# A change to a kernel

A Trainium2 kernel in Tile. Each change is traced through the code before it is run; then its result is given, and at the end why.

## The inputs

From the reference program:

~~~python
kernel_name = 'mk_conv_seq_d4_conv_nchw192_85d34d'
~~~

The reference program's inputs, by name, type and shape:

~~~text
x: float32 [4, 192, 56, 56]
L0_conv_bn_gamma: float32 [192]
L0_conv_bn_beta: float32 [192]
L0_conv_qkv_w: float32 [576, 192]
L0_conv_qkv_b: float32 [576]
L0_conv_dm_w: float32 [49, 64, 7, 7]
L0_conv_dm_b: float32 [49]
L0_conv_rel_bias: float32 [49, 6]
L0_conv_proj_w: float32 [192, 192]
L0_conv_proj_b: float32 [192]
L0_conv_c1_w: float32 [768, 192]
L0_conv_c1_b: float32 [768]
L0_conv_c2_w: float32 [192, 768]
L0_conv_c2_b: float32 [192]
L1_conv_wg1: float32 [32, 192]
L1_conv_bn2_g: float32 [32]
L1_conv_bn2_b: float32 [32]
L1_conv_bn2_m: float32 [32]
L1_conv_bn2_v: float32 [32]
L1_conv_wg2: float32 [32, 32]
L1_conv_bg2: float32 [32]
L1_conv_beta: float32 [1]
L1_conv_w1d: float32 [192, 192, 3]
L1_conv_b1d: float32 [192]
L1_conv_bn1_g: float32 [192]
L1_conv_bn1_b: float32 [192]
L1_conv_bn1_m: float32 [192]
L1_conv_bn1_v: float32 [192]
L2_conv_n1g: float32 [192]
L2_conv_n1b: float32 [192]
L2_conv_qkv_w: float32 [576, 192]
L2_conv_qkv_b: float32 [576]
L2_conv_temp: float32 [6, 1, 1]
L2_conv_rpb: float32 [225, 6]
L2_conv_proj_w: float32 [192, 192]
L2_conv_proj_b: float32 [192]
L2_conv_hft_w: float32 [192, 1, 3, 3]
L2_conv_hft_b: float32 [192]
L2_conv_n2g: float32 [192]
L2_conv_n2b: float32 [192]
L2_conv_fc1_w: float32 [768, 192]
L2_conv_fc1_b: float32 [768]
L2_conv_sgn_g: float32 [384]
L2_conv_sgn_b: float32 [384]
L2_conv_sg_w: float32 [384, 1, 3, 3]
L2_conv_sg_b: float32 [384]
L2_conv_fc2_w: float32 [192, 384]
L2_conv_fc2_b: float32 [192]
L3_conv_ln_w: float32 [192]
L3_conv_ln_b: float32 [192]
L3_conv_in_proj_w: float32 [384, 192]
L3_conv_conv_w: float32 [192, 1, 3, 3]
L3_conv_conv_b: float32 [192]
L3_conv_x_proj_w: float32 [4, 20, 192]
L3_conv_dt_proj_w: float32 [4, 192, 12]
L3_conv_dt_proj_b: float32 [4, 192]
L3_conv_A_log: float32 [4, 192, 4]
L3_conv_Ds: float32 [4, 192]
L3_conv_out_norm_w: float32 [192]
L3_conv_out_norm_b: float32 [192]
L3_conv_out_proj_w: float32 [192, 192]
~~~

## The kernel

This version passes the check below. Parts that the changes do not touch are left out, as marked.

~~~python
from contextlib import ExitStack
import numpy as np
import concourse.bacc as bacc
import concourse.bass as bass
import concourse.tile as tile
from concourse import mybir
from concourse.bass_utils import run_bass_kernel_spmd
from concourse.masks import make_identity
F32 = mybir.dt.float32
AF = mybir.ActivationFunctionType
ALU = mybir.AluOpType
AX = mybir.AxisListType
PSUM = bass.MemoryType.PSUM
DRAM = bass.MemoryType.DRAM
B, C, H, W = 4, 192, 56, 56
HW = H * W
HALF = 96
CH = 448
NCHUNK = HW // CH
EPS = 1e-5
HEADS, HD, WIN = 6, 32, 7
# ... lines 22 to 26 left out
WS, STRIDE, PADW = 8, 6, 62
NS, DTR, SCH = 4, 12, 784
NSC = HW // SCH
class Pack:
    def __init__(self, p):
        self.p, self.parts, self.at, self.n = p, [], {}, 0
# ... lines 33 to 37 left out
        self.at[name] = (self.n, a.shape)
# ... lines 39 to 64 left out
def pack_layer01(i):
# ... lines 66 to 88 left out
    conv = np.zeros((2, 64, 4, WIN, 2, K49), np.float32)
# ... lines 90 to 114 left out
def pack_layer2(i):
# ... lines 116 to 132 left out
    bias = g("rpb")[idx]
    p128.add("bias", np.tile(bias.transpose(0, 2, 1), (2, 1, 1)))
# ... lines 135 to 147 left out
    for at in (0, 32):
# ... lines 149 to 161 left out
    tiles = {}
# ... lines 163 to 168 left out
def pixels(ap):
    return ap.rearrange("(h p) n -> p h n", p=HALF)
def bcast(ap, axis, n):
    a = ap.unsqueeze(axis)
    shape = list(a.shape)
    shape[axis] = n
    return a.to_broadcast(shape)
def rows2(ap, w=W):
    return ap.rearrange("p (y x) -> p y x", x=w)
class Norm:
    def __init__(self, nc, pool, parts, groups):
# ... lines 180 to 182 left out
        self.eps = pool.tile([parts, 1], F32, name=f"eps_{parts}_{groups}")
        nc.vector.memset(self.eps, EPS)
    def __call__(self, work, psum, tag, src, out):
# ... lines 186 to 189 left out
        mean = psum.tile([P, CH], F32, name="ln_mean", tag=tag)
# ... lines 191 to 195 left out
        sq = work.tile([P, G, CH], F32, name="ln_sq", tag="ln_sq")
        nc.scalar.activation(sq, xc, AF.Square)
        var = psum.tile([P, CH], F32, name="ln_var", tag=tag)
        for k in range(G):
            nc.tensor.matmul(var, self.ones, sq[:, k], start=(k == 0), stop=(k == G - 1))
        rstd = work.tile([P, CH], F32, name="ln_rstd", tag="ln_rstd")
        nc.scalar.activation(rstd, var, AF.Sqrt, bias=self.eps)
# ... lines 203 to 205 left out
def dwconv3(nc, dst, pad, w, b):
    for t in range(9):
        src = pad[:, t // 3 : t // 3 + H, t % 3 : t % 3 + W]
# ... lines 209 to 218 left out
def layers01(tc, x_in, packs, aps, dst):
    nc = tc.nc
    with ExitStack() as ctx:
        const = ctx.enter_context(tc.tile_pool(name="a_const", bufs=1))
        dram = ctx.enter_context(tc.tile_pool(name="a_dram", bufs=1, space=DRAM))
# ... lines 224 to 228 left out
        with tc.tile_pool(name="a_stat", bufs=2) as sp:
# ... lines 230 to 255 left out
        with tc.tile_pool(name="a_ps0", bufs=1, space=PSUM) as ps0, tc.tile_pool(name="a_sb0", bufs=1) as sb0:
# ... lines 257 to 271 left out
            pv = ps0.tile([112, C], F32, name="pv")
            for h in range(2):
                nc.tensor.matmul(pv, bnr[:, h], w["a96.wv"][:, h], start=(h == 0), stop=(h == 1))
            nc.vector.tensor_add(v_bias, v_bias, pv)
# ... lines 276 to 298 left out
        with tc.tile_pool(name="a_zero", bufs=1) as zp:
# ... lines 300 to 304 left out
        xp = ctx.enter_context(tc.tile_pool(name="a_x", bufs=2))
        p1 = ctx.enter_context(tc.tile_pool(name="a_1", bufs=1))
        p2 = ctx.enter_context(tc.tile_pool(name="a_2", bufs=2))
        ps_conv = ctx.enter_context(tc.tile_pool(name="a_psc", bufs=2, space=PSUM))
        ps_t = ctx.enter_context(tc.tile_pool(name="a_pst", bufs=2, space=PSUM))
        ps_mm = ctx.enter_context(tc.tile_pool(name="a_psm", bufs=2, space=PSUM))
        ps_acc = ctx.enter_context(tc.tile_pool(name="a_psa", bufs=2, space=PSUM))
# ... lines 312 to 314 left out
        def begin(b):
            x = xp.tile([HALF, 2, HW], F32, name="x")
            nc.sync.dma_start(x, pixels(x_in[b]))
            xr = x.rearrange("p h (a y x) -> p h a y x", a=2, x=W)
            for c in range(7):
                xpc = p2.tile([HALF, 2, 4, 2, W], F32, name="xpc", tag="xpc")
                for h in range(2):
                    nc.scalar.copy(xpc[:, h].rearrange("p i a x -> p a i x"), xr[:, h, :, 4 * c : 4 * c + 4, :])
                vt = p2.tile([112, NG, 4, 64], F32, name="vt", tag="vt")
                for j in range(2):
                    pv = ps_mm.tile([112, 2, C], F32, name="pv", tag="mm")
                    for i in range(2):
                        for h in range(2):
                            nc.tensor.matmul(
                                pv[:, i],
                                xpc[:, h, 2 * j + i].rearrange("p a x -> p (a x)"),
                                w["a96.wv"][:, h],
                                start=(h == 0),
                                stop=(h == 1),
                            )
                    nc.vector.tensor_add(
                        vt[:, :, 2 * j : 2 * j + 2, :].rearrange("p g i c -> p i g c"),
                        pv.rearrange("p i (g c) -> p i g c", c=64),
                        bcast(v_bias, 1, 2).rearrange("p i (g c) -> p i g c", c=64),
                    )
                for a in range(2):
                    y0 = 3 + 28 * a + 4 * c
                    nc.sync.dma_start(
                        vmem[b % 2][:, 3 : 3 + W, y0 : y0 + 4, :].rearrange("g x y c -> x g (y c)"),
                        vt[56 * a : 56 * a + 56].rearrange("p g i c -> p g (i c)"),
                    )
            return x
        def logits(x, hd, attn, rsum, slot):
            q = qk_in[hd % 2]
            xr = x.rearrange("p h (i r x) -> p h i r x", r=2, x=W)
            for c in range(4):
                pq = ps_mm.tile([128, 7, W], F32, name="pqk", tag="mm")
# ... lines 352 to 360 left out
                for r in range(2):
                    i0 = 7 * c + 2 - r
                    s = slice(64 * r, 64 * r + 64)
                    nc.scalar.activation(
                        q[s, i0 : i0 + 7, 3 : 3 + W],
                        pq[s],
                        AF.Identity,
                        bias=qk_bias[s, hd : hd + 1],
                        scale=qk_scale[s],
                    )
            s98 = p2.tile([98, 14, 2, W], F32, name="s98", tag="s98")
            for c in range(4):
                pc = ps_conv.tile([98, 7, W], F32, name="pc")
                for m in range(4):
                    for dx in range(WIN):
                        t = m * WIN + dx
                        nc.tensor.matmul(
                            pc,
                            w["a128.conv"][:, t, :],
# ... lines 380 to 383 left out
                y0 = 7 * (c % 2)
                nc.scalar.activation(
                    s98[:, y0 : y0 + 7, c // 2, :], pc, AF.Identity, bias=rel_bias[:, hd : hd + 1]
                )
            for y0, n in ((0, 5), (5, 5), (10, 4)):
                pt = ps_t.tile([112, 5, 98], F32, name="pt")
                for i in range(n):
                    nc.tensor.transpose(
                        pt[:, i, :], s98[:, y0 + i].rearrange("p a x -> p (a x)"), ident[:98, :98]
                    )
                v = pt[:, :n, :].rearrange("p i (r k) -> p (i r) k", k=K49)
                mx = p2.tile([112, 10], F32, name="mx", tag="mx")
                nc.vector.tensor_reduce(mx[:, : 2 * n], v, AX.X, ALU.max)
                nc.vector.tensor_sub(attn[:, slot, 2 * y0 : 2 * (y0 + n), :], v, bcast(mx[:, : 2 * n], 2, K49))
            nc.scalar.activation(attn[:, slot], attn[:, slot], AF.Exp)
            nc.vector.tensor_reduce(rsum[:, slot], attn[:, slot], AX.X, ALU.add)
            nc.vector.reciprocal(rsum[:, slot], rsum[:, slot])
        def aggregate(b, g, attn, o, dxs):
            og = o[:, :, 64 * g : 64 * g + 64].rearrange("p y (h c) -> p y h c", c=HD)
            for dx in dxs:
# ... lines 404 to 409 left out
                for dy in range(WIN):
                    k = dy * WIN + dx
                    vv = v[:, dy : dy + 28, :].rearrange("p y (h c) -> p y h c", c=HD)
                    wt = bcast(attn[:, :, :, k].rearrange("p h y -> p y h"), 3, HD)
# ... lines 414 to 419 left out
        def normalize(g, rsum, o):
            og = o[:, :, 64 * g : 64 * g + 64].rearrange("p y (h c) -> p y h c", c=HD)
            nc.vector.tensor_mul(og, og, bcast(rsum.rearrange("p h y -> p y h"), 3, HD))
        def mlp(x, o):
            xr = x.rearrange("p h (a n) -> p h a n", a=2)
            for c in range(7):
                px = slice(4 * c * W, 4 * (c + 1) * W)
                ot = p2.tile([HALF, 2, 2, 4, W], F32, name="ot", tag="xpc")
                for h in range(2):
                    pt = ps_mm.tile([HALF, 4, 2, W], F32, name="pot", tag="mm")
                    for i in range(4):
                        nc.tensor.transpose(
                            pt[:, i].rearrange("p a x -> p (a x)"),
# ... lines 433 to 435 left out
                    nc.scalar.copy(ot[:, h].rearrange("p a i x -> p i a x"), pt)
                for h in range(2):
                    pp = ps_mm.tile([HALF, 2, CH // 2], F32, name="pp", tag="mm")
                    for k in range(2):
                        nc.tensor.matmul(
                            pp,
# ... lines 442 to 446 left out
                    nc.vector.scalar_tensor_tensor(
                        xr[:, h, :, px], pp, w["a96.proj_b"][:, h : h + 1], xr[:, h, :, px], ALU.add, ALU.add
                    )
                acc = [ps_acc.tile([HALF, 2, CH // 2], F32, name="pacc", tag="acc") for _ in range(2)]
                for m in range(6):
                    ph = ps_mm.tile([128, 2, CH // 2], F32, name="ph", tag="mm")
                    for k in range(2):
                        nc.tensor.matmul(
                            ph,
                            w["a96.c1T"][:, k, 128 * m : 128 * m + 128],
                            xr[:, k, :, px],
# ... lines 458 to 460 left out
                    hm = p2.tile([128, 2, CH // 2], F32, name="hm", tag="hm")
                    nc.scalar.activation(hm, ph, AF.Gelu, bias=w["a128.c1_b"][:, m : m + 1])
# ... lines 463 to 470 left out
                for h in range(2):
                    nc.vector.scalar_tensor_tensor(
                        xr[:, h, :, px], acc[h], w["a96.c2_b"][:, h : h + 1], xr[:, h, :, px], ALU.add, ALU.add
                    )
        def filters(x):
            gs = p1.tile([32, NCHUNK], F32, name="gs")
            for c in range(NCHUNK):
                pg = ps_mm.tile([32, CH], F32, name="pg", tag="mm")
                for h in range(2):
                    nc.tensor.matmul(
                        pg, w["a96.wg1T"][:, h], x[:, h, c * CH : (c + 1) * CH], start=(h == 0), stop=(h == 1)
                    )
                junk = p2.tile([32, CH], F32, name="junk", tag="hm")
                nc.scalar.activation(junk, pg, AF.Relu, bias=t2, scale=s2, accum_out=gs[:, c : c + 1])
# ... lines 485 to 487 left out
            px = ps_mm.tile([32, 1], F32, name="pxg", tag="mm")
            nc.tensor.matmul(px, w["a32.wg2T"], xg, start=True, stop=True)
            xt = p1.tile([32, 1], F32, name="xt")
            nc.scalar.activation(xt, px, AF.Tanh, bias=w["a32.bg2"])
# ... lines 492 to 494 left out
            psum_s = ps_mm.tile([32, 1], F32, name="pxs", tag="mm")
# ... lines 496 to 503 left out
            plo = ps_mm.tile([HALF, 32], F32, name="plo", tag="mm")
# ... lines 505 to 507 left out
            phi = ps_mm.tile([HALF, 32], F32, name="phi", tag="mm")
# ... lines 509 to 511 left out
            for h in range(2):
# ... lines 513 to 518 left out
                mm = p1.tile([HALF, 1], F32, name="m_max", tag="m_max")
                nc.vector.tensor_reduce(mm, mr, AX.X, ALU.max)
                nc.vector.scalar_tensor_tensor(m, mr, mm, m, ALU.is_equal, ALU.mult)
                pt = ps_mm.tile([32, HALF], F32, name="p_oh", tag="mm")
                nc.tensor.transpose(pt, m, ident[:HALF, :HALF])
                mt = p1.tile([32, HALF], F32, name="m_t", tag="m_t")
                nc.vector.tensor_copy(mt, pt)
                pf = ps_mm.tile([HALF, DCT * DCT], F32, name="p_f", tag="mm")
                nc.tensor.matmul(pf, mt, w["a32.basis"], start=True, stop=True)
                nc.vector.tensor_copy(filt[:, h], pf)
        def gate(b, x):
            yv = p1.tile([HALF, 2], F32, name="yv")
            for h in range(2):
                r1 = p1.tile([HALF, H * DCT], F32, name="pool_x")
                nc.vector.tensor_reduce(r1, x[:, h].rearrange("p (n i) -> p n i", i=H // DCT), AX.X, ALU.add)
                r2 = p1.tile([HALF, DCT * DCT], F32, name="pool_y")
                nc.vector.tensor_reduce(
                    r2.rearrange("p (a b) -> p a b", b=DCT),
                    r1.rearrange("p (a i b) -> p a b i", i=H // DCT, b=DCT),
# ... lines 538 to 544 left out
            py = ps_mm.tile([HALF, 2], F32, name="py", tag="mm")
# ... lines 546 to 557 left out
            for h in range(2):
                nc.scalar.activation(x[:, h], x[:, h], AF.Copy, scale=sc[:, h : h + 1])
            nc.sync.dma_start(pixels(dst[b]), x)
        units = [(b, g) for b in range(B) for g in range(NG)]
        xs, tiles = {}, {}
        def prepare(u, slot):
            b, g = units[u]
            if slot == 0:
                if g == 0:
                    xs[b] = begin(b)
# ... lines 568 to 575 left out
        for u, (b, g) in enumerate(units):
            if g == 0:
                o = p1.tile([112, 28, C], F32, name="o", tag="o")
            attn, rsum = tiles.pop(u)
# ... lines 580 to 586 left out
            if g == NG - 1:
                x = xs.pop(b)
# ... lines 589 to 592 left out
def strided(ap, step, n):
    return bass.AP(ap.tensor, ap.offset, [list(ap.ap[0]), [step, n]] + [list(d) for d in ap.ap[1:]])
def layer2(tc, src, packs, aps, dst):
    nc = tc.nc
    with ExitStack() as ctx:
        const = ctx.enter_context(tc.tile_pool(name="b_const", bufs=1))
# ... lines 599 to 605 left out
        with tc.tile_pool(name="b_ps0", bufs=1, space=PSUM) as ps0:
# ... lines 607 to 631 left out
        pp = ctx.enter_context(tc.tile_pool(name="b_p", bufs=1))
        for b in range(B):
            p = pp.tile([HALF, 2, HW], F32, name="p", tag="p")
            with ExitStack() as stage:
                l2_attention(nc, tc, stage, w, ident, ones, norm, src[b], p)
            with ExitStack() as stage:
                l2_mlp(nc, tc, stage, w, norm, norm_z, src[b], p, dst[b])
def l2_attention(nc, tc, stage, w, ident, ones, norm, src, p):
    p1 = stage.enter_context(tc.tile_pool(name="b_a1", bufs=1))
    p2 = stage.enter_context(tc.tile_pool(name="b_a2", bufs=2))
    ps = stage.enter_context(tc.tile_pool(name="b_aps", bufs=3, space=PSUM))
    ps1 = stage.enter_context(tc.tile_pool(name="b_aps1", bufs=1, space=PSUM))
    xn = p1.tile([97, 2, PADW, PADW], F32, name="xn")
    for k in range(2):
        nc.gpsimd.memset(xn[:, k], 0.0)
    nc.gpsimd.memset(xn[HALF:97, 0, 3 : 3 + H, 3 : 3 + W], 1.0)
# ... lines 648 to 650 left out
    for c in range(NCHUNK):
        xl = p2.tile([HALF, 2, 8, W], F32, name="xl", tag="xl")
        nc.sync.dma_start(xl.rearrange("p h y x -> p h (y x)"), pixels(src)[:, :, c * CH : (c + 1) * CH])
        norm(p2, ps, "mm", xl, xn[:HALF, :, 3 + 8 * c : 11 + 8 * c, 3 : 3 + W])
    def project(quads):
        nq = len(quads)
        xw = p2.tile([97, 2, 2, 4, 64], F32, name="xw", tag="xw")
        at = 0
        while at < nq:
            wy, t = divmod(quads[at], 5)
            n = min(nq - at, 5 - t)
            for k in range(2):
                for g in range(2):
                    y, x = STRIDE * (wy + 5 * g), STRIDE * 2 * t
                    nc.gpsimd.tensor_copy(
                        xw[:, k, g, 2 * at : 2 * (at + n)].rearrange("p w (y x) -> p w y x", x=WS),
                        strided(xn[:, k, y : y + WS, x : x + WS], STRIDE, 2 * n),
                    )
            at += n
        q, kk = (p2.tile([HALF, 2, 2, 4, 64], F32, name=n, tag=n) for n in ("q", "k"))
        for h in range(2):
            for wn, t in (("wq", q), ("wk", kk)):
                pq = ps.tile([HALF, 2, 4, 64], F32, name="pq", tag="mm")
# ... lines 674 to 682 left out
                if wn == "wq":
                    nc.scalar.activation(
                        t[:, h, :, : 2 * nq], pq[:, :, : 2 * nq], AF.Copy, scale=w["b96.temp"][:, h : h + 1]
                    )
                else:
                    nc.scalar.copy(t[:, h, :, : 2 * nq], pq[:, :, : 2 * nq])
        v = p2.tile([128, 2, 2, C], F32, name="v", tag="v")
        for i in range(nq):
            pv = ps.tile([128, 2, C], F32, name="pv", tag="mm")
            for g in range(2):
                for k in range(2):
                    r = 97 - k
                    nc.tensor.matmul(
                        pv[:, g],
# ... lines 697 to 701 left out
            nc.vector.tensor_copy(v[:, i], pv)
        return q, kk, v
    def softmax(nq, q, kk, h):
        s = ps1.tile([128, 3, 512], F32, name="s", tag="s")
        for hd in range(3):
            c = slice(32 * hd, 32 * hd + 32)
# ... lines 708 to 718 left out
        nc.vector.tensor_add(
            ev,
            s[:, :, : 128 * nq].rearrange("p h (i j) -> p h i j", j=64),
            bcast(w["b128.bias"][:, 3 * h : 3 * h + 3], 2, 2 * nq),
# ... lines 723 to 725 left out
        nc.vector.tensor_sub(ev, ev, bcast(mx[:, :, : 2 * nq], 3, 64))
        nc.scalar.activation(ev, ev, AF.Exp)
        return e
    def values(quads, v, e, h):
        nq = len(quads)
        et = p2.tile([128, 2, 3, 128], F32, name="et", tag="et")
        for i in range(nq):
            pt = ps.tile([128, 3, 128], F32, name="pt", tag="mm")
            for hd in range(3):
                nc.tensor.transpose(
                    pt[:, hd], e[:, hd, 2 * i : 2 * i + 2].rearrange("p w j -> p (w j)"), ident
                )
            nc.scalar.copy(et[:, i], pt)
        for wx in range(2):
            r = slice(64 * wx, 64 * wx + 64)
            os = ps1.tile([HALF, 2, 2, 2, 64], F32, name=f"os{wx}", tag=f"os{wx}")
            for hd in range(3):
                c = slice(32 * hd, 32 * hd + 32)
# ... lines 744 to 761 left out
    before = None
    for q0 in range(0, 25, 2):
        quads = list(range(q0, min(q0 + 2, 25)))
        q, kk, v = project(quads)
        for h in range(2):
            e = softmax(len(quads), q, kk, h)
            if before is not None:
# ... lines 769 to 771 left out
    for h in range(2):
        o, s = (acc[:, h, j, 3 : 3 + H, 3 : 3 + W] for j in range(2))
        nc.vector.reciprocal(s, s)
        nc.vector.tensor_mul(o, o, s)
    for c in range(NCHUNK):
        for h in range(2):
            po = ps.tile([HALF, 8, W], F32, name="po", tag="mm")
            for k in range(2):
                nc.tensor.matmul(
                    po,
# ... lines 782 to 786 left out
            nc.scalar.activation(
                rows2(p[:, h, c * CH : (c + 1) * CH]), po, AF.Identity, bias=w["b96.proj_b"][:, h : h + 1]
            )
def l2_mlp(nc, tc, stage, w, norm, norm_z, src, p, dst):
    p1 = stage.enter_context(tc.tile_pool(name="b_m1", bufs=1))
    p2 = stage.enter_context(tc.tile_pool(name="b_m2", bufs=2))
    ps = stage.enter_context(tc.tile_pool(name="b_mps", bufs=6, space=PSUM))
    F = W + 2
    def chunk(c):
        return slice(c * CH, (c + 1) * CH)
# ... lines 797 to 806 left out
    def add_up(t, u, n):
        m = n // 2
        uv = bcast(u.rearrange("p (y x) -> p y x", x=m), 3, 2)
        for r in range(2):
            v = t.rearrange("p (y r x s) -> p y r x s", r=2, x=m, s=2)[:, :, r]
            nc.vector.tensor_add(v, v, uv)
# ... lines 813 to 819 left out
    pad = p1.tile([HALF, 2, F, F], F32, name="pad", tag="pad")
    sv = s2.rearrange("p (h y x) -> p h y x", h=2, x=W // 2)
    for h in range(2):
        zero_border(nc, pad[:, h])
        pv = p[:, h].rearrange("p (y r x s) -> p y r x s", r=2, x=W // 2, s=2)
        for r in range(2):
            nc.vector.tensor_sub(
                pad[:, h, 1 + r : 1 + H : 2, 1 : 1 + W].rearrange("p y (x s) -> p y x s", s=2),
                pv[:, :, r],
                bcast(sv[:, h], 3, 2),
            )
    gate = p1.tile([HALF, 2, HW], F32, name="gate", tag="big")
    for h in range(2):
        dwconv3(nc, rows2(gate[:, h]), pad[:, h], w["b96.hft_w"][:, h], w["b96.hft_b"][:, h : h + 1])
        nc.scalar.activation(gate[:, h], gate[:, h], AF.Sigmoid)
        nc.vector.tensor_mul(p[:, h], p[:, h], gate[:, h])
    xn = p1.tile([HALF, 2, HW], F32, name="xn2", tag="pad")
    for c in range(NCHUNK):
        xl = p2.tile([HALF, 2, CH], F32, name="xl2", tag="xl2")
        nc.sync.dma_start(xl, pixels(src)[:, :, chunk(c)])
        nc.gpsimd.tensor_add(p[:, :, chunk(c)], p[:, :, chunk(c)], xl)
        norm(p2, ps, "mm", p[:, :, chunk(c)], xn[:, :, chunk(c)])
    def fc1(m, c):
        pz = ps.tile([128, CH], F32, name="pz", tag="mm")
        for k in range(2):
            nc.tensor.matmul(
                pz,
                w["b96.fc1T"][:, k, 128 * m : 128 * m + 128],
                xn[:, k, chunk(c)],
# ... lines 849 to 851 left out
        return pz
# ... lines 853 to 855 left out
    for c in range(NCHUNK):
        for m in range(3):
            nc.scalar.activation(
                z2[:, m, 1 + 8 * c : 9 + 8 * c, 1 : 1 + W],
                rows2(fc1(3 + m, c)),
                AF.Gelu,
                bias=w["b128.fc1_b"][:, 3 + m : 4 + m],
            )
    for c in range(NCHUNK):
        zc = z2[:, :, 1 + 8 * c : 9 + 8 * c, 1 : 1 + W]
        norm_z(p2, ps, "mm", zc, zc)
        for m in range(3):
            nc.scalar.activation(
                zc[:, m],
                zc[:, m],
                AF.Identity,
                bias=w["b128.sgn_b"][:, m : m + 1],
                scale=w["b128.sgn_g"][:, m : m + 1],
            )
    g = p1.tile([128, 3, HW], F32, name="g", tag="big")
    for m in range(3):
        dwconv3(nc, rows2(g[:, m]), z2[:, m], w["b128.sg_w"][:, m], w["b128.sg_b"][:, m : m + 1])
    for c in range(NCHUNK):
        z1 = p2.tile([128, 3, CH], F32, name="z1", tag="ln_xc")
        for m in range(3):
            nc.scalar.activation(z1[:, m], fc1(m, c), AF.Gelu, bias=w["b128.fc1_b"][:, m : m + 1])
        nc.gpsimd.tensor_mul(z1, z1, g[:, :, chunk(c)])
        out = p2.tile([HALF, 2, CH], F32, name="out2", tag="xl2")
        for h in range(2):
            po = ps.tile([HALF, CH], F32, name="po2", tag="mm")
            for m in range(3):
                nc.tensor.matmul(
                    po, w["b128.fc2T"][:, m, HALF * h : HALF * h + HALF], z1[:, m], start=(m == 0), stop=(m == 2)
                )
            nc.vector.scalar_tensor_tensor(
                out[:, h], po, w["b96.fc2_b"][:, h : h + 1], p[:, h, chunk(c)], ALU.add, ALU.add
            )
        nc.sync.dma_start(pixels(dst)[:, :, chunk(c)], out)
def layer3(tc, src, packs, aps, dst):
    nc = tc.nc
    with ExitStack() as ctx:
        const = ctx.enter_context(tc.tile_pool(name="c_const", bufs=1))
        dram = ctx.enter_context(tc.tile_pool(name="c_dram", bufs=1, space=DRAM))
        w = load_packs(nc, const, packs, aps)
        inT = w["c96.inT"]
        in_b = const.tile([HALF, 4], F32, name="in_b")
        with tc.tile_pool(name="c_ps0", bufs=1, space=PSUM) as ps0:
            pb = ps0.tile([HALF, 4], F32, name="pb")
            for m in range(4):
                for k in range(2):
                    nc.tensor.matmul(
                        pb[:, m : m + 1],
                        inT[:, k, HALF * m : HALF * m + HALF],
                        w["c96.ln_b"][:, k : k + 1],
                        start=(k == 0),
                        stop=(k == 1),
                    )
            nc.vector.tensor_copy(in_b, pb)
        for k in range(2):
            nc.vector.tensor_scalar_mul(inT[:, k], inT[:, k], w["c96.ln_w"][:, k : k + 1])
        a_neg = const.tile([128, 4, 6], F32, name="a_neg")
        nc.scalar.activation(a_neg, w["c128.A_log"], AF.Exp)
        nc.vector.tensor_scalar_mul(a_neg, a_neg, -1.0)
        d_sum = const.tile([HALF, 2], F32, name="d_sum")
        nc.vector.tensor_reduce(d_sum, w["c96.Ds"], AX.X, ALU.add)
        ones = const.tile([HALF, HALF], F32, name="c_ones")
        nc.vector.memset(ones, 1.0 / C)
        eps = const.tile([HALF, 1], F32, name="c_eps")
        nc.vector.memset(eps, EPS)
        ident = const.tile([HALF, HALF], F32, name="c_ident")
        make_identity(nc, ident)
        diag = const.tile([HALF, 2, 9, HALF], F32, name="diag")
        for h in range(2):
            for t in range(9):
                nc.vector.tensor_scalar_mul(diag[:, h, t], ident, w["c96.conv_w"][:, h, t : t + 1])
        per = ctx.enter_context(tc.tile_pool(name="c_per", bufs=1))
        p2 = ctx.enter_context(tc.tile_pool(name="c_2", bufs=2))
        ps = ctx.enter_context(tc.tile_pool(name="c_ps", bufs=4, space=PSUM))
# ... lines 934 to 941 stand in the diff
        last = per.tile([128, 2, 6], F32, name="last")
        prods = [[dram.tile([40, HW], F32, name=f"prod{b}_{o}") for o in range(2)] for b in range(B)]
# ... lines 944 to 1071 stand in the diff
            for s in range(2)
            for o in range(2)
            for c in (range(NSC) if s == 0 else reversed(range(NSC)))
        ]
        loaded, sized = {}, {}
        def load(t):
            b, o, s, c = steps[t]
            px = slice(c * SCH, (c + 1) * SCH)
            m = prods[b][o]
            dr = p2.tile([64, SCH], F32, name="dr", tag="dr")
            for h in range(2):
                nc.sync.dma_start(dr[32 * h : 32 * h + DTR], m[20 * s : 20 * s + DTR, px])
            bc = []
            for i in range(2):
                r = 20 * s + DTR + NS * i
                v = p2.tile([128, SCH], F32, name=f"bc{i}", tag=f"bc{i}")
                nc.sync.dma_start(v, bcast(m[r : r + NS, px], 1, 32))
                bc.append(v)
            loaded[t] = (dr, *bc)
        def sizes(t):
            b, o, s, c = steps[t]
            px = slice(c * SCH, (c + 1) * SCH)
            dr, b_, c_ = loaded.pop(t)
            dts, dus = [], []
            k = o + 2 * s
            for h in range(2):
                dts.append(p2.tile([HALF, SCH], F32, name=f"dt{h}", tag=f"dt{h}"))
                dus.append(p2.tile([HALF, SCH], F32, name=f"du{h}", tag=f"du{h}"))
            for a in range(2):
                cols = slice(a * SC2, (a + 1) * SC2)
                pds = [ps.tile([HALF, SC2], F32, name="pd", tag="mm") for h in range(2)]
                for h in range(2):
                    nc.tensor.matmul(
                        pds[h],
                        w["c128.dtw"][32 * h : 32 * h + DTR, k, HALF * h : HALF * h + HALF],
                        dr[32 * h : 32 * h + DTR, cols],
                        start=True,
                        stop=True,
                    )
                for h in range(2):
                    nc.scalar.activation(dts[h][:, cols], pds[h], AF.Softplus, bias=w["c96.dt_b"][:, h, k : k + 1])
            exp_set()
            sized[t] = (dts, dus, b_, c_)
            def mul(h):
                u = us[b % 2]
                if o == 0:
                    nc.vector.tensor_mul(dus[h], dts[h], u[:, h, px])
                else:
                    uv = u[:, h].rearrange("p (y x) -> p x y", x=W)[:, px.start // H : px.stop // H]
                    nc.vector.tensor_mul(rows2(dus[h], H), rows2(dts[h], H), uv)
            return mul
        groups = [(t, h, j) for t in range(len(steps)) for h in range(2) for j in range(3)]
        reps = {}
        def rep(tiles, key, pool, tag):
            t, h, j = key
            r = slice(32 * j, 32 * j + 32)
            pr = pool.tile([128, 1024], F32, name=tag, tag=tag)
            for lo, hi in ((0, 512), (512, SCH)):
                yield nc.tensor.matmul(
                    pr[:, lo:hi], w["c96.rep"][r], tiles[h][r, lo:hi], start=True, stop=True
                )
            reps[tag, key] = pr[:, :SCH]
        def repeat(i):
            parts = []
            if i >= 0:
                parts.append(rep(sized[groups[i][0]][1], groups[i], ps_u, "rep_u"))
            if i + AHEAD < len(groups):
                key = groups[i + AHEAD]
                parts.append(rep(sized[key[0]][0], key, ps_d, "rep_d"))
            for _ in range(3):
                for p in parts:
                    next(p, None)
            if i + AHEAD < len(groups):
                t, h, j = key
                b, o, s, c = steps[t]
                da = p2.tile([128, SCH], F32, name="da", tag="da", bufs=AHEAD + 1)
                g = 3 * h + j
                k = o + 2 * s
                nc.scalar.activation(da, reps.pop(("rep_d", key)), AF.Exp, scale=a_neg[:, k, g : g + 1])
                reps["da", key] = da
        def add_y(t, h, hs):
            b, o, s, c = steps[t]
            px = slice(c * SCH, (c + 1) * SCH)
            u = us[b % 2]
            for a in range(2):
                py = ps.tile([HALF, SC2], F32, name="py", tag="mm")
                cols = slice(a * SC2, (a + 1) * SC2)
                for j in range(3):
                    nc.tensor.matmul(
                        py[32 * j : 32 * j + 32], w["c128.sum"], hs[j][:, cols], start=True, stop=True
                    )
                pa = slice(px.start + a * SC2, px.start + (a + 1) * SC2)
                if o == 0 and s == 0:
                    nc.vector.scalar_tensor_tensor(
                        y[:, h, pa], u[:, h, pa], d_sum[:, h : h + 1], py, ALU.mult, ALU.add
                    )
                elif o == 0:
                    nc.vector.tensor_add(y[:, h, pa], y[:, h, pa], py)
                else:
                    yv = y[:, h].rearrange("p (y x) -> p x y", x=W)[:, pa.start // H : pa.stop // H]
                    nc.vector.tensor_add(yv, yv, rows2(py, H))
        def run(gen, n=None):
            while n is None or n > 0:
                if next(gen, gen) is gen:
                    return
                if n is not None:
# ... lines 1178 to 1184 stand in the diff
                mul(h)
# ... lines 1186 to 1199 stand in the diff
                    load(t + 1)
                if (h, j) == (0, 2) and t + 1 < len(steps):
                    mul = sizes(t + 1)
                dts, dus, b_, c_ = sized[t]
                repeat(i)
# ... lines 1205 to 1212 stand in the diff
                head = c == (NSC - 1 if s else 0)
                nc.vector.tensor_tensor_scan(st[:, r], da[:, r], st[:, r], 0.0 if head else l0, ALU.mult, ALU.add)
                nc.gpsimd.tensor_copy(l1, st[:, 0:1] if s else st[:, SCH - 1 : SCH])
                nc.gpsimd.tensor_mul(st, st, c_)
                hs.append(st)
                if j == 2:
                    waiting.append((i + 2, t, h, hs))
                    hs = []
                while waiting and waiting[0][0] <= i:
                    add_y(*waiting.pop(0)[1:])
# ... lines 1223 to 1238 stand in the diff
        return nc.dram_tensor(name, shape, F32, kind="ExternalInput").ap()
    x = dram_in("x", [B, C, HW])
    aps = [{n: dram_in(n, [p.p, p.n]) for n, p in layer.items()} for layer in packs]
    aps[0].update({n: dram_in(n, list(a.shape)) for n, a in extra.items()})
    out = nc.dram_tensor("out", [B, C, HW], F32, kind="ExternalOutput").ap()
    with tile.TileContext(nc) as tc:
        with tc.tile_pool(name="between", bufs=1, space=DRAM) as dram:
            x1 = [dram.tile([C, HW], F32, name=f"x1_{b}") for b in range(B)]
            x2 = [dram.tile([C, HW], F32, name=f"x2_{b}") for b in range(B)]
            layers01(tc, [x[b] for b in range(B)], packs[0], aps[0], x1)
            layer2(tc, x1, packs[1], aps[1], x2)
            layer3(tc, x2, packs[2], aps[2], [out[b] for b in range(B)])
    return nc
def kernel(**inputs):
    x = np.asarray(inputs["x"])
    layer01, extra = pack_layer01(inputs)
    packs = [layer01, pack_layer2(inputs), pack_layer3(inputs)]
    arrays = {"x": np.ascontiguousarray(x.reshape(B, C, HW)), **extra}
    for layer in packs:
        arrays.update({n: p.array() for n, p in layer.items()})
    nc = build(packs, extra)
    res = run_bass_kernel_spmd(nc, [arrays], core_ids=[0])
    return np.asarray(res.results[0]["out"]).reshape(B, C, H, W)
~~~

## The check

Each version is built for the chip and then run in the instruction-level simulator with its race detector on. The run must end, and the outputs must be finite and agree with the reference within bounds. A version can fail by a data race, a semaphore race, a deadlock, NaN or inf, wrong values, a read of memory that it has not written, or a refusal by the build. The simulator fills memory that was never written with NaN and refuses most reads of bytes that still belong to an earlier tile. Tile gives a tile its slot at its first write; tiles of one tag take their slots in the order in which the code first writes them, while other ready work may be reordered; a deadlock over slots is found when the kernel is built.

## Change 1, to the kernel above

~~~diff
--- before.py
+++ after.py
@@ -934,8 +934,6 @@
         ps_u = ctx.enter_context(tc.tile_pool(name="c_psu", bufs=1, space=PSUM))
         ps_d = ctx.enter_context(tc.tile_pool(name="c_psd", bufs=1, space=PSUM))
         SC2 = SCH // 2
-        R7 = 7
-        CP = R7 * W
         AHEAD = 2
         us = [per.tile([HALF, 2, HW], F32, name=f"u{i}") for i in range(2)]
         y = per.tile([HALF, 2, HW], F32, name="y")
@@ -944,128 +942,151 @@
         zmem = [dram.tile([C, HW], F32, name=f"zmem{b}") for b in range(B)]
         def exp_set():
             nc.scalar.preload_act_table_set("natural_log_exp_and_others")
-        def layer_norm(x, out, n):
-            mean = ps.tile([HALF, 512], F32, name="ln_mean", tag="mm")[:, :n]
+        def layer_norm(x, out):
+            mean = ps.tile([HALF, CH], F32, name="ln_mean", tag="mm")
             for k in range(2):
                 nc.tensor.matmul(mean, ones, x[:, k], start=(k == 0), stop=(k == 1))
             nc.vector.tensor_sub(out, x, bcast(mean, 1, 2))
-            sq = p2.tile([HALF, 2, 504], F32, name="ln_sq", tag="sq", bufs=1)[:, :, :n]
+            sq = p2.tile([HALF, 2, CH], F32, name="ln_sq", tag="sq")
             nc.scalar.activation(sq, out, AF.Square)
             yield
-            var = ps.tile([HALF, 512], F32, name="ln_var", tag="mm")[:, :n]
+            var = ps.tile([HALF, CH], F32, name="ln_var", tag="mm")
             for k in range(2):
                 nc.tensor.matmul(var, ones, sq[:, k], start=(k == 0), stop=(k == 1))
-            rstd = p2.tile([HALF, 504], F32, name="ln_rstd", tag="rstd", bufs=1)[:, :n]
-            nc.scalar.activation(rstd, var, AF.Ln, bias=eps)
-            nc.scalar.activation(rstd, rstd, AF.Exp, scale=-0.5)
-            nc.vector.tensor_mul(out, out, bcast(rstd, 1, 2))
-        def begin(b):
+            nc.scalar.activation(var, var, AF.Ln, bias=eps)
+            nc.scalar.activation(var, var, AF.Exp, scale=-0.5)
+            nc.vector.tensor_mul(out, out, bcast(var, 1, 2))
+            yield
+        pads = {}
+        def begin(b, c):
             u = us[b % 2]
-            for c in range(H // R7):
-                y0, y1 = max(R7 * c - 1, 0), min(R7 * c + R7 + 1, H)
-                n = (y1 - y0) * W
-                at = y0 - (R7 * c - 1)
-                xl = p2.tile([HALF, 2, 504], F32, name="xl", tag="xl")[:, :, :n]
-                nc.sync.dma_start(xl, pixels(src[b])[:, :, y0 * W : y1 * W])
-                pad = p2.tile([HALF, 2, R7 + 2, W + 2], F32, name="pad3", tag="pad", bufs=1)
-                nc.gpsimd.memset(pad[:, :, :, 0 : W + 2 : W + 1], 0.0)
-                if c == 0:
-                    nc.gpsimd.memset(pad[:, :, 0], 0.0)
-                if y1 == H:
-                    nc.gpsimd.memset(pad[:, :, R7 + 1], 0.0)
+            xl = p2.tile([HALF, 2, CH], F32, name="xl", tag="xl")
+            nc.sync.dma_start(xl, pixels(src[b])[:, :, c * CH : (c + 1) * CH])
+            pad = p2.tile([HALF, 2, 11, W + 2], F32, name="pad3", tag="pad")
+            pads[b, c] = pad
+            nc.gpsimd.memset(pad[:, :, :, 0 : W + 2 : W + 1], 0.0)
+            if c == 0:
+                nc.gpsimd.memset(pad[:, :, 1], 0.0)
+            else:
+                nc.gpsimd.tensor_copy(pad[:, :, 0:2, 1 : 1 + W], pads.pop((b, c - 1))[:, :, 8:10, 1 : 1 + W])
+            if c == NCHUNK - 1:
+                nc.gpsimd.memset(pad[:, :, 10], 0.0)
+            yield
+            xn = p2.tile([HALF, 2, CH], F32, name="xn3", tag="xn")
+            yield from layer_norm(xl, xn)
+            for m in range(2):
+                px = ps.tile([HALF, CH], F32, name="px", tag="mm")
+                for k in range(2):
+                    nc.tensor.matmul(
+                        px, inT[:, k, HALF * m : HALF * m + HALF], xn[:, k], start=(k == 0), stop=(k == 1)
+                    )
+                nc.scalar.activation(
+                    pad[:, m, 2:10, 1 : 1 + W], rows2(px), AF.Identity, bias=in_b[:, m : m + 1]
+                )
                 yield
-                xn = p2.tile([HALF, 2, 504], F32, name="xn3", tag="xn")[:, :, :n]
-                yield from layer_norm(xl, xn, n)
+            y0, y1 = max(8 * c - 1, 0), 8 * c + (8 if c == NCHUNK - 1 else 7)
+            n = y1 - y0
+            at = y0 - (8 * c - 1)
+            px = slice(y0 * W, y1 * W)
+            zt = p2.tile([HALF, 2, CH], F32, name="zt", tag="zt", bufs=1)
+            pz, pc = [], []
+            for h in range(2):
+                pz.append(ps.tile([HALF, CH], F32, name="pz3", tag="mm"))
+                for k in range(2):
+                    nc.tensor.matmul(
+                        pz[h],
+                        inT[:, k, HALF * (2 + h) : HALF * (3 + h)],
+                        xn[:, k],
+                        start=(k == 0),
+                        stop=(k == 1),
+                    )
+                nc.scalar.activation(zt[:, h], pz[h], AF.Identity, bias=in_b[:, 2 + h : 3 + h])
                 yield
-                for m in range(2):
-                    px = ps.tile([HALF, 512], F32, name="px", tag="mm")[:, :n]
-                    for k in range(2):
-                        nc.tensor.matmul(
-                            px, inT[:, k, HALF * m : HALF * m + HALF], xn[:, k], start=(k == 0), stop=(k == 1)
-                        )
-                    nc.scalar.activation(
-                        pad[:, m, at : at + y1 - y0, 1 : 1 + W], rows2(px), AF.Identity, bias=in_b[:, m : m + 1]
-                    )
+            for h in range(2):
+                pc.append(ps.tile([HALF, 512], F32, name="pconv", tag="mm"))
+                pv = rows2(pc[h][:, : n * W])
+                for t in range(9):
+                    nc.tensor.matmul(
+                        pv,
+                        diag[:, h, t],
+                        pad[:, h, at + t // 3 : at + t // 3 + n, t % 3 : t % 3 + W],
+                        start=(t == 0),
+                        stop=(t == 8),
+                    )
+                    if t % 3 == 2 and t < 8:
+                        yield
+                if h == 0:
+                    yield
+            for h in range(2):
+                nc.scalar.activation(
+                    u[:, h, px], pc[h][:, : n * W], AF.Silu, bias=w["c96.conv_b"][:, h : h + 1]
+                )
+            nc.scalar.activation(zt, zt, AF.Silu)
+            exp_set()
+            yield
+            nc.sync.dma_start(pixels(zmem[b])[:, :, c * CH : (c + 1) * CH], zt)
+            yield from product(b, 0, px, u[:, :, px])
+        def begin_columns(b, c):
+            uv = us[b % 2].rearrange("p h (y x) -> p h x y", x=W)[:, :, 8 * c : 8 * c + 8]
+            yield from product(b, 1, slice(c * CH, (c + 1) * CH), uv)
+        def product(b, o, px, u):
+            n = px.stop - px.start
+            pp = ps.tile([40, 512], F32, name="pxp", tag="mm")[:, :n]
+            for k in range(2):
+                nc.tensor.matmul(pp, w["c96.xpT"][:, k, o], u[:, k], start=(k == 0), stop=(k == 1))
+            t = p2.tile([40, 512], F32, name="pt", tag="pt")[:, :n]
+            nc.scalar.copy(t, pp)
+            yield
+            nc.sync.dma_start(prods[b][o][:, px], t)
+        def final(b, c):
+            px = slice(c * CH, (c + 1) * CH)
+            xl = p2.tile([HALF, 2, CH], F32, name="xl3", tag="xl")
+            nc.sync.dma_start(xl, pixels(src[b])[:, :, px])
+            sz = p2.tile([HALF, 2, CH], F32, name="sz", tag="sz", bufs=1)
+            nc.sync.dma_start(sz, pixels(zmem[b])[:, :, px])
+            yn = p2.tile([HALF, 2, CH], F32, name="yn", tag="xn")
+            yield from layer_norm(y[:, :, px], yn)
+            for h in range(2):
+                nc.scalar.activation(
+                    yn[:, h],
+                    yn[:, h],
+                    AF.Identity,
+                    bias=w["c96.out_norm_b"][:, h : h + 1],
+                    scale=w["c96.out_norm_w"][:, h : h + 1],
+                )
+            nc.gpsimd.tensor_mul(yn, yn, sz)
+            yield
+            for h in range(2):
+                po = ps.tile([HALF, CH], F32, name="po", tag="mm")
+                for k in range(2):
+                    nc.tensor.matmul(
+                        po,
+                        w["c96.outT"][:, k, HALF * h : HALF * h + HALF],
+                        yn[:, k],
+                        start=(k == 0),
+                        stop=(k == 1),
+                    )
+                nc.vector.tensor_add(xl[:, h], xl[:, h], po)
                 yield
-                zo = (R7 * c - y0) * W
-                zt = p2.tile([HALF, 2, CP], F32, name="zt", tag="zt", bufs=1)
-                pc = []
-                for h in range(2):
-                    px = ps.tile([HALF, CP], F32, name="px", tag="mm")
-                    for k in range(2):
-                        nc.tensor.matmul(
-                            px,
-                            inT[:, k, HALF * (2 + h) : HALF * (3 + h)],
-                            xn[:, k, zo : zo + CP],
-                            start=(k == 0),
-                            stop=(k == 1),
-                        )
-                    nc.scalar.activation(zt[:, h], px, AF.Silu, bias=in_b[:, 2 + h : 3 + h])
-                for h in range(2):
-                    px = ps.tile([HALF, R7, W], F32, name="pconv", tag="mm")
-                    for t in range(9):
-                        nc.tensor.matmul(
-                            px,
-                            diag[:, h, t],
-                            pad[:, h, t // 3 : t // 3 + R7, t % 3 : t % 3 + W],
-                            start=(t == 0),
-                            stop=(t == 8),
-                        )
-                    nc.scalar.activation(
-                        rows2(u[:, h, c * CP : (c + 1) * CP]), px, AF.Silu, bias=w["c96.conv_b"][:, h : h + 1]
-                    )
-                exp_set()
-                nc.sync.dma_start(pixels(zmem[b])[:, :, c * CP : (c + 1) * CP], zt)
-                yield
-                product(b, 0, c)
-                yield
-            for c in range(W // R7):
-                product(b, 1, c)
-                yield
-        def product(b, o, c):
-            u = us[b % 2]
-            px = ps.tile([40, CP], F32, name="pxp", tag="mm")
-            for k in range(2):
-                if o == 0:
-                    v = u[:, k, c * CP : (c + 1) * CP]
-                else:
-                    v = u[:, k].rearrange("p (y x) -> p x y", x=W)[:, c * R7 : (c + 1) * R7]
-                nc.tensor.matmul(px, w["c96.xpT"][:, k, o], v, start=(k == 0), stop=(k == 1))
-            t = p2.tile([40, CP], F32, name="pt", tag="pt")
-            nc.scalar.copy(t, px)
-            nc.sync.dma_start(prods[b][o][:, c * CP : (c + 1) * CP], t)
-        def final(b):
-            for c in range(H // R7):
-                px = slice(c * CP, (c + 1) * CP)
-                xl = p2.tile([HALF, 2, 504], F32, name="xl3", tag="xl")[:, :, :CP]
-                nc.sync.dma_start(xl, pixels(src[b])[:, :, px])
-                sz = p2.tile([HALF, 2, CP], F32, name="sz", tag="sz", bufs=1)
-                nc.sync.dma_start(sz, pixels(zmem[b])[:, :, px])
-                yn = p2.tile([HALF, 2, 504], F32, name="yn", tag="xn")[:, :, :CP]
-                yield from layer_norm(y[:, :, px], yn, CP)
-                for h in range(2):
-                    nc.scalar.activation(
-                        yn[:, h],
-                        yn[:, h],
-                        AF.Identity,
-                        bias=w["c96.out_norm_b"][:, h : h + 1],
-                        scale=w["c96.out_norm_w"][:, h : h + 1],
-                    )
-                yield
-                nc.vector.tensor_mul(yn, yn, sz)
-                for h in range(2):
-                    po = ps.tile([HALF, CP], F32, name="po", tag="mm")
-                    for k in range(2):
-                        nc.tensor.matmul(
-                            po,
-                            w["c96.outT"][:, k, HALF * h : HALF * h + HALF],
-                            yn[:, k],
-                            start=(k == 0),
-                            stop=(k == 1),
-                        )
-                    nc.vector.tensor_add(xl[:, h], xl[:, h], po)
-                nc.sync.dma_start(pixels(dst[b])[:, :, px], xl)
-                yield
+            nc.sync.dma_start(pixels(dst[b])[:, :, px], xl)
+        def chain(gens, depth):
+            gens = list(gens)
+            active = []
+            while gens or active:
+                while gens and len(active) < depth:
+                    active.append(gens.pop(0))
+                    if len(active) > 1:
+                        break
+                for g in list(active):
+                    if next(g, g) is g:
+                        active.remove(g)
+                    else:
+                        yield
+        def begin_all(b, depth):
+            yield from chain((begin(b, c) for c in range(NCHUNK)), depth)
+            yield from chain((begin_columns(b, c) for c in range(NCHUNK)), depth)
+        def final_all(b, depth):
+            yield from chain((final(b, c) for c in range(NCHUNK)), depth)
         steps = [
             (b, o, s, c)
             for b in range(B)
@@ -1178,7 +1199,7 @@
                     n -= 1
         with tc.manual_schedule(engines={mybir.EngineType.PE, mybir.EngineType.Activation, mybir.EngineType.DVE, mybir.EngineType.Pool}):
             exp_set()
-            run(begin(0))
+            run(begin_all(0, 2))
             load(0)
             mul = sizes(0)
             for h in range(2):
@@ -1186,14 +1207,13 @@
             load(1)
             for i in range(-AHEAD, 0):
                 repeat(i)
-            ahead, behind, hs, waiting = iter(()), iter(()), [], []
+            ahead, behind, hs, waiting, quota = iter(()), iter(()), [], [], 0.0
             for i, key in enumerate(groups):
                 t, h, j = key
                 b, o, s, c = steps[t]
-                first = 6 * 4 * NSC * b
-                at = i - first
+                at = i - 6 * 4 * NSC * b
                 if at == 0:
-                    ahead = begin(b + 1) if b + 1 < B else iter(())
+                    ahead = begin_all(b + 1, 1) if b + 1 < B else iter(())
                 if (h, j) == (0, 0) and 0 < t < len(steps) - 1:
                     if steps[t + 1][0] != b:
                         run(ahead)
@@ -1205,8 +1225,7 @@
                 da = reps.pop(("da", key))
                 g = 3 * h + j
                 st = p2.tile([128, SCH], F32, name="st", tag="st", bufs=6)
-                ru = reps.pop(("rep_u", key))
-                nc.vector.tensor_mul(st, ru, b_)
+                nc.vector.tensor_mul(st, reps.pop(("rep_u", key)), b_)
                 r = slice(None, None, -1 if s else 1)
                 l0 = last[:, t % 2, g : g + 1]
                 l1 = last[:, (t + 1) % 2, g : g + 1]
@@ -1223,16 +1242,22 @@
                 if t + 1 < len(steps) and h == 1 and j < 2:
                     mul(j)
                 if at == 1 and b > 0:
-                    behind = final(b - 1)
-                if at > 0:
-                    run(behind, 3 if at < 4 else 1)
-                if at > 12:
-                    run(ahead, 1)
+                    behind = final_all(b - 1, 1)
+                if 0 < at < 4:
+                    run(behind, 4)
+                elif 4 <= at < 16:
+                    run(behind, 2)
+                else:
+                    run(behind)
+                    quota += 1.45
+                    while quota >= 1:
+                        run(ahead, 1)
+                        quota -= 1
                 if h == 1 and j == 2:
                     del sized[t]
             while waiting:
                 add_y(*waiting.pop(0)[1:])
-            run(final(B - 1))
+            run(final_all(B - 1, 3))
 def build(packs, extra):
     nc = bacc.Bacc("TRN2", target_bir_lowering=False, num_devices=1)
     def dram_in(name, shape):
~~~

### Trace

1. Hunks in order.
 - Hunk 1 drops `R7` and `CP`.
 - Hunk 2 rewrites `layer_norm`, `begin`, `product` and `final` for 448-pixel chunks. It gives tags `sq` and `pad` two slots and keeps `zt` and `sz` at `bufs=1`. It adds the `pads` dictionary, `begin_columns`, `chain`, `begin_all` and `final_all`.
 - Hunk 3 replaces `run(begin(0))` with `run(begin_all(0, 2))`.
 - Hunk 4 uses `begin_all(b + 1, 1)` and adds `quota`.
 - Hunk 5 inlines `ru`.
 - Hunk 6 changes the pacing of `behind` and `ahead`, and ends with `run(final_all(B - 1, 3))`.

2. Removed names. `R7` and `CP` occurred in the old `begin`, `product` and `final`, all replaced. `CH` = 448 and `NCHUNK` = 7 are module constants. No printed line still uses the old names. Closed.

3. Space. Bytes per partition:
 - `us` 50176 and `y` 25088.
 - The 23 slots of [.., 784] (dr 2, bc 4, dt 4, du 4, da 3, st 6) at 3136 make 72128.
 - `xl` 7168, `xn` 7168, `sq` 7168, `pad` 2 x 5104 = 10208, `zt` 3584, `sz` 3584, `pt` 4096.
 - `diag` 6912, ones and ident 768.
 - That is 198048. The weights whose shapes show (inT 3072, outT 1536, dtw about 3072, xpT 640, rep 512, sum 128) bring it to roughly 207000, against about 208 KiB usable.

 The remaining pack fields are left out and small where indexed. No overflow is shown. PSUM: `c_ps` has 4 banks, and `rep_u` and `rep_d` are [128,1024] fp32, two banks each, so 8 in all. That fits.

4. Operands of the new `layer_norm`. ACT reads and writes fp32 `var` in PSUM in place, which the Trainium skill's PSUM page allows for 4-byte dtypes. `nc.vector.tensor_mul(out, out, bcast(var, 1, 2))` has one PSUM input, also allowed. `nc.gpsimd.tensor_mul(yn, yn, sz)` and the gpsimd copy of `pad` touch SBUF only. Closed.

5. Row arithmetic in `begin`. `pad` has 11 rows; row r stands for image row 8c - 2 + r.
 - c = 0: y0, y1 = 0, 7; at = 1; the conv reads rows 1..9. Row 1 is zeroed and rows 2..9 are projected.
 - c = 3: y0, y1 = 23, 31; n = 8; at = 0; rows 0..9.
 - c = 6: 47, 56; n = 9; rows 0..10, with row 10 zeroed; n * W = 504 <= 512, one bank.

 The ranges tile 0..56 without gaps. Correct if the carried rows 0 and 1 hold the previous chunk's rows 8 and 9.

6. `chain` with depth 2, run by hand. `active` is empty. The inner loop appends g0; `len(active) > 1` is false, so it appends g1 and breaks. Both begin in the same round. Each round then advances g0 once and g1 once, so g0 and g1 run in lockstep.

7. Are the carried rows written before they are read? Round 1: g0 runs its load, its memsets and stops at the first `yield`. g1 then runs `nc.gpsimd.tensor_copy(pad[:, :, 0:2, 1 : 1 + W], pads.pop((b, c - 1))[:, :, 8:10, 1 : 1 + W])`. The writer of rows 8:10, `nc.scalar.activation(pad[:, m, 2:10, 1 : 1 + W], ...)`, is issued by g0 only after its two `layer_norm` yields. Before that, only columns 0 and 57 and row 1 of pad 0 are written. So the copy takes bytes nobody wrote in this tile. As a simulator run this would be an unwritten read. The fault stands; its rank depends on whether the build ends.

8. `zt` with one slot, under the same lockstep. The code sits in `tc.manual_schedule(engines={... PE, Activation, DVE, Pool})`, whose name and engine list indicate that these four engines keep the code's order.
 - Both generators have the same count of yields. First: memsets. Second and third: `layer_norm`. Fourth and fifth: m = 0, 1. Sixth: after `zt` half 0.
 - Round 6: g0 issues `nc.scalar.activation(zt[:, h], pz[h], ...)`, the first write of zt0, and yields. g1 then issues the same line as the first write of zt1.
 - `zt = p2.tile([HALF, 2, CH], F32, name="zt", tag="zt", bufs=1)`, so zt1 needs zt0 released.
 - zt0's remaining accessors are g0's half-1 activation (round 7), `nc.scalar.activation(zt, zt, AF.Silu)` after the convolutions, and the store to `zmem`.
 - The half-1 activation and the Silu lie on ACT behind g1's write of zt1.

 The cycle: zt1's write waits for zt0's release; the release waits for zt0's later ACT instructions; these wait in ACT order for zt1's write. ACT is in that engine list, so zt0's later ACT instructions cannot be taken ahead of zt1's write.

9. Could a stagger save it? zt0's Silu comes seven `yield`s after its first write (two after z, two inside each convolution, one between). An offset of one round would not separate them, and the code has none. The cycle closes on the first two chunks of batch 0, in `run(begin_all(0, 2))`.

10. The end, `final_all(B - 1, 3)`. Rounds start f0 and f1 together, then f2 in round 2.
 - f2's `tensor_sub` writes the third `xn` tile, with two slots, so it waits for yn0, last read by f0's `po` matmuls in rounds 4 and 5.
 - f2's `var` matmul, in round 3, needs its `sq`, hence that sub, and precedes those `po` matmuls on PE.

 A second cycle of the same kind.

11. Depth 1 in the main loop. With one generator active at a time, chunk c - 1 ends before chunk c starts, so `pads.pop` reads written rows there and `zt` turns over in order. `behind` is drained by `run(behind)` at at = 16 before `ahead` starts, so the two do not mix there. `quota` only paces `ahead`; the boundary still has `run(ahead)`. Closed.

12. Weighing. The `zt` cycle and the `xn` cycle rest on printed order and slot counts, given that `manual_schedule` keeps the listed order. The unwritten `pad` rows are equally definite but show only when the program is simulated. A slot deadlock is found while the kernel is built, so it comes first. If the build did end, the unwritten read would be met instead. The forecast is a deadlock over the single `zt` slot.

Verdict before the run: it deadlocks (chance of passing: 3 in 100).

### Result

The version deadlocked.

~~~text
DeadlockException: Deadlock detected!
Tile pad3_23126 (needed by I-23127, InstMemset from kernel.py::967) is waiting for a slot of tag 'pad' of pool 'c_2' (bufs=2); all of that tag's slots are held by pad3_22994, pad3_22999.
Tile xl_23256 (needed by I-23257, InstDMACopy from kernel.py::964) is waiting for a slot of tag 'xl' (without tag= or offset=, a tile's tag is its name) of pool 'c_2' (bufs=2); all of that tag's slots are held by xl_23124, xl_23129.
Tile zt_23049 (needed by I-23053, InstActivation from kernel.py::1003) is waiting for a slot of tag 'zt' (without tag= or offset=, a tile's tag is its name) of pool 'c_2' (bufs=1); all of that tag's slots are held by zt_23044.
Tile pconv_23066 (needed by I-23067, InstMatmult from kernel.py::1009) is waiting for a slot of tag 'mm' of pool 'c_ps' (bufs=4); all of that tag's slots are held by pconv_23062, pz3_23050, pz3_23054, pz3_23058.
If the tiles on a line above must be live at the same time, raise bufs= for their tag or give some of them another tag.
  line 1284, in kernel: nc = build(packs, extra)
  line 1269, in build: with tile.TileContext(nc) as tc:
~~~

## Trying a fix

Step 8 found it: I-23053 is the second chunk's `zt` activation, waiting for zt_23049 while zt_23044 holds the only slot. The `pconv`, `pad` and `xl` lines follow from the stall. Chunks need a stagger, which also mends steps 7 and 10; further slots would not cure step 7.

~~~diff
--- before.py
+++ after.py
@@ -1070,12 +1070,13 @@
                 yield
             nc.sync.dma_start(pixels(dst[b])[:, :, px], xl)
-        def chain(gens, depth):
+        def chain(gens, depth, lag):
             gens = list(gens)
             active = []
+            age = 0
             while gens or active:
-                while gens and len(active) < depth:
+                if gens and (not active or (len(active) < depth and age >= lag)):
                     active.append(gens.pop(0))
-                    if len(active) > 1:
-                        break
+                    age = 0
+                age += 1
                 for g in list(active):
                     if next(g, g) is g:
@@ -1084,8 +1085,8 @@
                         yield
         def begin_all(b, depth):
-            yield from chain((begin(b, c) for c in range(NCHUNK)), depth)
-            yield from chain((begin_columns(b, c) for c in range(NCHUNK)), depth)
+            yield from chain((begin(b, c) for c in range(NCHUNK)), depth, 8)
+            yield from chain((begin_columns(b, c) for c in range(NCHUNK)), depth, 1)
         def final_all(b, depth):
-            yield from chain((final(b, c) for c in range(NCHUNK)), depth)
+            yield from chain((final(b, c) for c in range(NCHUNK)), depth, 3)
         steps = [
             (b, o, s, c)
~~~

With lag 8, a chunk's first `zt` write follows the earlier chunk's `zmem` store in round 14, and its carry copy in round 9 follows the `pad` writes of rounds 4 and 5. At most three `mm` banks are then live. With lag 3, `xl`, `sz` and `xn` turn over in code order. Depth 1 keeps its order. The remaining risk is SBUF space near 207000 bytes, left-out lines, or a value fault that the deadlock hid. Chance of passing: 77 in 100.

The patched version passed the check.

The pass confirms the stagger for the check; the build no longer stops, though the patched version was not run on a chip. It cures the fault and gives up the lockstep start and the third live `final`: at lag 3 the first ends in round 6 and the third starts in round 7. "At most three `mm` banks" holds for the startup only; in the main loop two `pconv` and two `pd` make four. None of the three lags (8, 1 and 3) was tested alone.

## Why change 1 failed

When all slots of a tag are held, there must be at least one whose freeing work does not stand, on an engine that keeps its order, behind the next first write or behind work that waits for that write. The rule comes from slots given at first write and from the code order that `tc.manual_schedule` appears to keep. Before the change one `begin` generator looped over the chunks, so each `zt` was stored before the next was written.

On a chip. The build stops while the instructions are being ordered, so no program exists and nothing reaches a chip.

The trace in hindsight. The trace's forecast was right; steps 6, 8 and 9 decided it. Step 11 is false where it says "at at = 16 before `ahead` starts". At `at == 0` neither range matches, so the `else` branch runs; `ahead` then advances before `behind` is set at `at == 1`: once for b = 1, and twice for b = 2, where a quota of 0.90 is left over. `behind` also runs out at `at == 15`, not 16: 12 + 24 calls exceed its 35 yields. The patched version leaves that pacing as it was and passes. Step 8 took `manual_schedule` to keep code order; the results fit that. Step 7's early `pad` copy and step 10's `xn` cycle were not met in a run of their own, and the stagger removes both. Step 3 rested partly on left-out fields; the pass shows that the tiles fit, since the patch changes no tile, but does not confirm the byte count.

To carry over. When generators are interleaved under a fixed engine order, number each tag's first write and last access by round; if the tag has no free slot, a next first write deadlocks when the work that would free one stands behind it on the same engine, or behind work on another engine that waits for it.
